# A change to a kernel

A Trainium2 kernel in raw Bass. Each change is traced through the code before it is run; then its result is given, and at the end why.

## The inputs

From the reference program:

~~~python
kernel_name = 'mk_gnn_preln_d2_gnn_r32_42a811'
~~~

The reference program's inputs, by name, type and shape:

~~~text
x: float32 [3125, 256]
src: int32 [50000]
dst: int32 [50000]
edge_attr_64: float32 [50000, 64]
edge_type_64: int32 [50000]
L0_gnn_W1: float32 [320, 256]
L0_gnn_b1: float32 [256]
L0_gnn_W2: float32 [256, 256]
L0_gnn_b2: float32 [256]
L0_gnn_Wg: float32 [320, 256]
L0_gnn_bg: float32 [256]
L0_gnn_gamma: float32 [256]
L0_gnn_beta: float32 [256]
L1_gnn_query_emb: float32 [256]
L1_gnn_Wq: float32 [256, 256]
L1_gnn_bq: float32 [256]
L1_gnn_Wk: float32 [256, 256]
L1_gnn_bk: float32 [256]
L1_gnn_Wv: float32 [256, 256]
L1_gnn_bv: float32 [256]
L1_gnn_rel_w: float32 [64, 64]
L1_gnn_Wo: float32 [256, 256]
L1_gnn_bo: float32 [256]
L1_gnn_gamma: float32 [256]
L1_gnn_beta: float32 [256]
~~~

## The kernel

This version passes the check below. Parts that the changes do not touch are left out, as marked.

~~~python
import concourse.bass as bass
from concourse import mybir
from contextlib import ExitStack
NODES, EDGES, HID, EDGE_DIM, RELS, HEADS = 3125, 50000, 256, 64, 64, 4
P = 128
HEAD = HID // HEADS
CHUNK = 256
CHUNKS = -(-EDGES // CHUNK)
WINDOWS = -(-NODES // P)
WPAD = WINDOWS + WINDOWS % 2
BLOCKS = CHUNKS + WINDOWS - 1
HALF_C = CHUNKS // 2
# ... lines 13 to 15 left out
BIG = 1e30
EPS = 1e-5
SLOTS = 4
EARLY = 13
SHARES = 64
# ... lines 21 to 36 stand in the diff
    ds = bass.ds
    edge_in_tab = nc.dram_tensor("edge_in_tab", (WPAD * P, 2 * HID), f32, kind="Internal").ap()
    kv_tab = nc.dram_tensor("kv_tab", (WPAD * P, KVW), f32, kind="Internal").ap()
    row_tab = nc.dram_tensor("row_tab", (BLOCKS, 2, 2 * CHUNK), bf16, kind="Internal").ap()
    step_tab = nc.dram_tensor("step_tab", (BLOCKS, HEADS, CHUNK + 1), f32, kind="Internal").ap()
    rows_tab = nc.dram_tensor("rows_tab", (2, P, WPAD * HID), f32, kind="Internal").ap()
    ctx = ExitStack()
    with ctx:
        def sem(name):
            return ctx.enter_context(nc.semaphore(name))
        def sems(name, n):
            return [sem(f"{name}{i}") for i in range(n)]
        def sb(where, name, shape, dt):
            return where.enter_context(nc.sbuf_tensor(name, shape, dt))
# ... lines 51 to 53 left out
        iota_node = sb(ctx, "iota_node", [P, P], f32)
        iota_part = sb(ctx, "iota_part", [P, 1], f32)
        eps_col = sb(ctx, "eps_col", [P, 1], f32)
        one_col = sb(ctx, "one_col", [P, 1], f32)
# ... lines 58 to 63 left out
        rel_col = sb(ctx, "rel_col", [P, BLOCKS, 2], f32)
        slot_i = sb(ctx, "slot_i", [1, BLOCKS], i32)
# ... lines 66 to 69 left out
        ht_hi = sb(ctx, "ht_hi", [P, 2, 2, P], f32r)
        ht_lo = sb(ctx, "ht_lo", [P, 2, 2, P], f32r)
# ... lines 72 to 74 left out
        l0 = ExitStack()
        with l0:
            gath = sb(l0, "gath", [P, SLOTS, 2, 2 * HID], f32)
            w_edge_hi = sb(l0, "w_edge_hi", [P, 2 * HID], f32r)
            w_edge_lo = sb(l0, "w_edge_lo", [P, 2 * HID], f32r)
            w2_hi = sb(l0, "w2_hi", [P, 2, HID], f32r)
            w2_lo = sb(l0, "w2_lo", [P, 2, HID], f32r)
            b2_parts = sb(l0, "b2_parts", [2 * SHARES, HID], f32r)
            ea_in = sb(l0, "ea_in", [P, SLOTS, CHUNK], f32)
            ea_parts = sb(l0, "ea_parts", [P, SLOTS, CHUNK], f32r)
            relu_hi = sb(l0, "relu_hi", [P, 2, 2 * CHUNK], f32r)
            relu_lo = sb(l0, "relu_lo", [P, 2, 2 * CHUNK], f32r)
            gate = sb(l0, "gate", [P, 2, 2 * HID], f32)
            gate_in = sb(l0, "gate_in", [P, 2, 2 * HID], f32)
            msg_hi = sb(l0, "msg_hi", [P, 2, 2, HID], f32r)
# ... lines 90 to 95 stand in the diff
            jump = sb(l0, "jump", [HALF_C, 2], f32)
            first_b = sb(l0, "first_b", [HALF_C, 2], f32)
            last_b = sb(l0, "last_b", [HALF_C, 2], f32)
            src_chunk = sb(l0, "src_chunk", [P, CHUNKS, 2], i32)
            ones_c = sb(l0, "ones_c", [P, CHUNK], f32)
            win_f = sb(l0, "win_f", [1, BLOCKS], f32)
            neg_off = sb(l0, "neg_off", [1, BLOCKS], f32)
            pro = ExitStack()
            with pro:
                dst_row = sb(pro, "dst_row", [HALF_B, 2, CHUNK], f32)
                far_row = sb(pro, "far_row", [HALF_B, 2, CHUNK], f32)
                step_row = sb(pro, "step_row", [HALF_B, 2, CHUNK + 1], f32)
# ... lines 108 to 122 left out
            msg = sb(l0, "msg", [P, MSGS, 2 * HID], f32)
        l1 = ExitStack()
        with l1:
# ... lines 126 to 141 left out
            with qt:
                q_tab = sb(qt, "q_tab", [P, WINDOWS, 2, HID], f32r)
                a0 = ExitStack()
                with a0:
                    wqkv_hi = sb(a0, "wqkv_hi", [P, 2, 3 * HID], f32r)
                    wqkv_lo = sb(a0, "wqkv_lo", [P, 2, 3 * HID], f32r)
                    b_qkv_sb = sb(a0, "b_qkv_sb", [P, 3 * HID], f32)
                    qkv_row = sb(a0, "qkv_row", [P, 2, KVW + HID], f32)
# ... lines 150 to 155 stand in the diff
                    s_row = sb(a1, "s_row", [P, CHUNK], f32)
                    carry = sb(a1, "carry", [HEADS, 2, BATCH], f32)
                    carry_col = sb(a1, "carry_col", [P, 2], f32)
                    top = sb(a1, "top", [HEADS, 2], f32)
                    factor = sb(a1, "factor", [P, HEADS], f32)
                    weight_col = sb(a1, "weight_col", [P, 2, 2, ROWS], f32)
                    weighted = sb(a1, "weighted", [P, 2, 2, VALW], f32)
                    hot1 = sb(a1, "hot1", [P, 2, 2, P], f32)
# ... lines 164 to 180 left out
        def kept(slot, first, n):
            if slot < KEEP - 12:
                return kept_more[:, slot, :].rearrange("p (i f) -> p i f", i=2)[:, :, first:first + n]
            at = slot - (KEEP - 12)
# ... lines 185 to 191 stand in the diff
        pool_step, consts, act_consts = sem("pool_step"), sem("consts"), sem("act_consts")
        d_step, a_step = sem("d_step"), sem("a_step")
        counted, cumulated, sel_ready, rows_ready, off_ready, cols_ready, meta_ready = (
            sem(n) for n in ("counted", "cumulated", "sel_ready", "rows_ready", "off_ready", "cols_ready", "meta_ready"))
        w_hi_done, w_lo_done, wqkv_hi_done, wqkv_lo_done, bo_hi_done, bo_lo_done = (
            sem(n) for n in ("w_hi_done", "w_lo_done", "wqkv_hi_done", "wqkv_lo_done", "bo_hi_done", "bo_lo_done"))
        var_done, std_done, norm_done = sem("var_done"), sem("std_done"), sem("norm_done")
        h_done, ht_ready, ht_hi_done, ht_lo_done, proj_ready, row_ready = (
            sem(n) for n in ("h_done", "ht_ready", "ht_hi_done", "ht_lo_done", "proj_ready", "row_ready"))
        row_stored = sems("row_stored", 2)
        gath_in, ea_arrived = sems("gath_in", SLOTS), sems("ea_arrived", SLOTS)
        idx_done, ea_hi_done, ea_lo_done, z_ready, relu_hi_done, relu_lo_done, gate_done, core_ready = (
            sem(n) for n in ("idx_done", "ea_hi_done", "ea_lo_done", "z_ready", "relu_hi_done", "relu_lo_done",
                             "gate_done", "core_ready"))
# ... lines 206 to 211 stand in the diff
            sem(n) for n in ("h2_done", "ht2_ready", "ht2_hi_done", "ht2_lo_done", "qkv_ready", "qkv_done",
                             "q_hi_done", "q_lo_done"))
        kv_stored = sems("kv_stored", 2)
        brow_in, kept_in = sems("brow_in", BROWS), sems("kept_in", BATCH)
        idx1_done, hot_t_done, key_ready, key_copied, query_fetched, query_ready, prod_done, scores_ready = (
            sem(n) for n in ("idx1_done", "hot_t_done", "key_ready", "key_copied", "query_fetched", "query_ready",
                             "prod_done", "scores_ready"))
        far_done, steps_known, steps_out, steps_arrived = sem("far_done"), sem("steps_known"), sem("steps_out"), sems("steps_arrived", 2)
        scores_copied, local_done, ends_done, ends_ready, ran, carried, topped, shrunk, carry_done, carry_ready = (
            sem(n) for n in ("scores_copied", "local_done", "ends_done", "ends_ready", "ran", "carried", "topped", "shrunk",
                             "carry_done", "carry_ready"))
        col_done, forth_done, back_done, max_done, exp_done, factor_done, expt_ready, weights_done, rescaled = (
            sem(n) for n in ("col_done", "forth_done", "back_done", "max_done", "exp_done", "factor_done", "expt_ready",
                             "weights_done", "rescaled"))
        weighted_done, hot1_done, agg_ready, agg_added = (
            sem(n) for n in ("weighted_done", "hot1_done", "agg_ready", "agg_added"))
        rows_saved, rows_back = sems("rows_saved", 2), sem("rows_back")
        v_arrived, y_stored = sems("v_arrived", 2), sem("y_stored")
        ow_in, inv_done, mean_done, mix_done, mt_ready, mt_hi_done, mt_lo_done, o_ready, o_done = (
            sem(n) for n in ("ow_in", "inv_done", "mean_done", "mix_done", "mt_ready", "mt_hi_done", "mt_lo_done",
                             "o_ready", "o_done"))
        x2_normed, x2_scaled, x2_scaled_early, y_early_done, y_late_done = (
            sem(n) for n in ("x2_normed", "x2_scaled", "x2_scaled_early", "y_early_done", "y_late_done"))
        idx_seen, rel_in, rel_done, agg_zero = sem("idx_seen"), sem("rel_in"), sem("rel_done"), sem("agg_zero")
        segments_known = sem("segments_known")
        def after(engine, signal, n):
            if not isinstance(n, int) or n > 0:
                engine.wait_ge(signal, n)
        def pipeline(engine, stages, count, body, straight=False):
            rounds = count // body
            def step(k, u):
                for stage, lag in stages:
                    if isinstance(k, int) and not 0 <= body * k + u - lag < count:
                        continue
                    stage(k + (u - lag) // body, (u - lag) % body)
            peeled = -(-max(lag for _, lag in stages) // body) + 1
            for k in range(peeled):
                for u in range(body):
                    step(k, u)
            if straight:
                for k in range(peeled, rounds):
                    for u in range(body):
                        step(k, u)
            else:
                with engine.Fori(peeled, rounds) as k:
                    for u in range(body):
                        step(k, u)
# ... lines 259 to 277 stand in the diff
        block = ctx.enter_context(nc.Block())
        @block.sync
        def _(sp):
            for kind, array in enumerate((src, dst, etype)):
                sp.dma_start(nat_i[:, kind, :, :], array[0:CHUNKS, :].rearrange("(g p) e -> p g e", g=2)).then_inc(nat_in, 16)
            with nc.allow_non_contiguous_dma(reason="one number a chunk"):
                sp.dma_start(ends_i[:, 2, :], dst[1:CHUNKS + 1, 0:1].rearrange("(g p) o -> p (g o)", g=2)).then_inc(nat_in, 16)
# ... lines 285 to 288 left out
            for half in range(2):
                rows = slice(half * EDGE_DIM, (half + 1) * EDGE_DIM)
                sp.dma_start(w_edge[rows, 0:HID], w1[HID:HID + EDGE_DIM, :]).then_inc(w_in, 16)
                sp.dma_start(w_edge[rows, HID:], wg[HID:HID + EDGE_DIM, :]).then_inc(w_in, 16)
# ... lines 293 to 302 left out
            for r in range(2):
                for h in range(HEADS):
                    sp.dma_start(step_tab[r * HALF_B:(r + 1) * HALF_B, h, :], step_row[:, r, :]).then_inc(steps_out, 16)
            def store_rows(k, q):
# ... lines 307 to 314 stand in the diff
                    sp.dma_start(ea_in[half * EDGE_DIM:(half + 1) * EDGE_DIM, slot, :], chunk).then_inc(ea_arrived[slot], 16)
            chunks_and_blocks(sp, [(load_edges, 0, CHUNKS)])
            sp.wait_ge(sum_added, BLOCKS)
            sp.dma_start(wqkv_sb, wqkv.rearrange("(c p) n -> p c n", p=P)).then_inc(rel_in, 16)
# ... lines 319 to 321 left out
            def store_keys_values(k, q):
                w = 2 * k + q
                sp.wait_ge(qkv_done, w + 1)
                sp.dma_start(kv_tab[ds(w * P, P), :], qkv_row[:, q, 0:KVW]).then_inc(kv_stored[q], 16)
# ... lines 326 to 335 left out
            def load_block_row(k, q):
                b = KEEP * k + q
                slot = q % BROWS
                after(sp, hot_t_done, b - BROWS + 1)
                for half in range(2):
                    sp.dma_start(block_row[half * RELS:(half + 1) * RELS, slot, :, :].rearrange("p k e -> p (k e)"),
                                 row_tab[ds(b, 1), half, :].to_broadcast([RELS, 2 * CHUNK])).then_inc(brow_in[slot], 16)
            def load_steps(k, q):
                if q % BATCH == 0:
                    g, half = 2 * k + q // BATCH, q // BATCH
                    after(sp, max_done, g - 1)
                    sp.dma_start(steps_in[0:ROWS, half, :], step_tab[ds(KEEP * k + q, BATCH), :, :].rearrange("b h e -> (b h) e")).then_inc(steps_arrived[half], 16)
# ... lines 348 to 360 left out
            for w in range(WINDOWS):
                rows = min(P, NODES - w * P)
# ... lines 363 to 369 left out
        def _(pool):
            steps = [0]
            def step(ins):
                steps[0] += 1
                ins.then_inc(pool_step, 1)
                pool.wait_ge(pool_step, steps[0])
# ... lines 376 to 472 left out
            g.tensor_tensor(xs_back[:], xs_back[:], ln1_sb[:, 1:2, :].to_broadcast([P, WINDOWS, HID]), ALU.add).then_inc(beta1_added, 1)
            pool.wait_ge(inv_done, 1)
            for w in range(WINDOWS):
                heads = agg[:, w, :].rearrange("p (h d) -> p h d", h=HEADS)[:, :, 0:HEAD]
                g.tensor_tensor(heads, heads, inv[:, w, :].unsqueeze(2).to_broadcast([P, HEADS, HEAD]), ALU.mult).then_inc(mean_done, 1)
            pool.wait_ge(beta1_added, 1)
            for w in range(EARLY + 1):
                if w < EARLY:
                    pool.wait_ge(x2_normed, w + 1)
                    g.tensor_tensor(hs_back[:, w, :], hs_back[:, w, :], ln1_sb[:, 0, :], ALU.mult).then_inc(x2_scaled_early, 1)
                if w >= 1:
                    pool.wait_ge(x2_scaled_early, w)
                    g.tensor_tensor(hs_back[:, w - 1, :], hs_back[:, w - 1, :], xs_back[:, w - 1, :], ALU.add).then_inc(y_early_done, 1)
        @block.scalar
        def _(act):
# ... lines 488 to 491 left out
            s.copy(w_node_hi[:], w_node[:]).then_inc(w_hi_done, 1)
            s.copy(w_edge_hi[:], w_edge[:]).then_inc(w_hi_done, 1)
            s.copy(w2_hi[:], w2_sb[:]).then_inc(w_hi_done, 1)
            s.copy(b2_parts[:], b2_sb[:]).then_inc(w_hi_done, 1)
            def normed(done):
                def stage(k, q):
                    w = 2 * k + q
                    s.activation(hs[:, ds(w, 1), :].rearrange("p o f -> p (o f)"),
                                 xs[:, ds(w, 1), :].rearrange("p o f -> p (o f)"), ACT.Relu,
                                 bias=shift[:, ds(w, 1)], scale=rstd[:, ds(w, 1)]).then_inc(done, 1)
                return stage
            def high_rows(k, q):
# ... lines 504 to 506 left out
                s.copy(ht_hi[:, q, :, :], bank[q][:, 0:HID].rearrange("p (c n) -> p c n", c=2)).then_inc(ht_hi_done, 1)
            def far_rows(k, q):
                if isinstance(k, int) and k == 0 and q == 0:
                    act.wait_ge(meta_ready, 1)
                    s.mul(far_row[:].rearrange("p r e -> p (r e)"), bank[2][0:HALF_B, :], FAR_APART).then_inc(far_done, 1)
            act.wait_ge(var_done, 1)
# ... lines 513 to 552 stand in the diff
            s.activation(std[:], mean_var[:, :, 1], ACT.Sqrt, bias=eps_col[:]).then_inc(std_done, 1)
            act.wait_ge(norm_done, 2)
            def norm_messages(k, q):
                w = 2 * k + q
                rows = hs[:, ds(w, 1), :].rearrange("p o f -> p (o f)")
                s.activation(rows, rows, ACT.Identity, bias=shift[:, ds(w, 1)], scale=rstd[:, ds(w, 1)]).then_inc(n1_done, 1)
            pipeline(act, [(norm_messages, 0)], WPAD, 2, straight=True)
            act.wait_ge(var_done, 3)
            s.activation(std[:], mean_var[:, :, 1], ACT.Sqrt, bias=eps_col[:]).then_inc(std_done, 1)
# ... lines 562 to 575 left out
            def high_parts(k, q):
# ... lines 577 to 580 left out
                s.mul(q_tab[:, ds(w, 1), 0, :].rearrange("p o f -> p (o f)"), qkv_row[:, q, KVW:], 1 / HEAD ** 0.5).then_inc(q_hi_done, 1)
            pipeline(act, [(enhance, 1), (normed(h2_done), 0), (high_parts, 3)], WPAD, 2)
            def fetch_query(k, q):
# ... lines 584 to 586 left out
                s.copy(q_now[:, q % 2, :, :].rearrange("p t f -> p (t f)"),
                       q_tab[:, ds(w, 1), :, :].rearrange("p o t f -> p (o t f)")).then_inc(query_fetched, 1)
            def copy_keys(k, q):
                b = KEEP * k + q
                act.wait_ge(key_ready, b + 1)
                s.copy(kept(q, 0, CHUNK), bank[q % 2][:].rearrange("p (c e) -> p c e", c=2)).then_inc(key_copied, 1)
            def copy_scores(k, q):
                if q % BATCH == BATCH - 1:
# ... lines 595 to 597 left out
                    s.copy(s_row[:], bank[4][:, 0:CHUNK]).then_inc(scores_copied, 1)
            def exponents(k, q):
# ... lines 600 to 606 left out
            def copy_weights(k, q):
                if q % BATCH == BATCH - 1:
                    g, half = 2 * k + q // BATCH, q // BATCH
                    act.wait_ge(expt_ready, g + 1)
                    after(act, weighted_done, BATCH * (g - 1))
# ... lines 612 to 618 stand in the diff
            def deviation(n, some):
                act.wait_ge(var_done, n)
                s.activation(std[:, some], mean_var[:, some, 1], ACT.Sqrt, bias=eps_col[:]).then_inc(std_done, 1)
            def norm_output(w):
                s.activation(hs_back[:, w, :], hs_back[:, w, :], ACT.Identity, bias=shift[:, w:w + 1], scale=rstd[:, w:w + 1]).then_inc(x2_normed, 1)
            for w in range(WINDOWS):
                act.wait_ge(mt_ready, w + 1)
                after(act, o_ready, w - 1)
                s.copy(ht_hi[:, w % 2, :, :], bank[w % 2][:, 0:HID].rearrange("p (c n) -> p c n", c=2)).then_inc(mt_hi_done, 1)
# ... lines 628 to 641 left out
        def _(dve):
            v = nc.vector
            steps = [0]
            def step(ins):
                steps[0] += 1
                ins.then_inc(d_step, 1)
                dve.wait_ge(d_step, steps[0])
# ... lines 649 to 655 left out
            v.scalar_tensor_tensor(count[:], in0=ends_w[:, 1, :], scalar=1.0, in1=ends_w[:, 0, :], op0=ALU.add, op1=ALU.subtract).then_inc(counted, 1)
            v.scalar_tensor_tensor(jump[:], in0=ends_w[:, 2, :], scalar=-1.0, in1=ends_w[:, 1, :], op0=ALU.add, op1=ALU.subtract).then_inc(counted, 1)
# ... lines 658 to 674 left out
            v.tensor_tensor(w_node_lo[:], w_node[:], w_node_hi[:], ALU.subtract).then_inc(w_lo_done, 1)
            v.tensor_tensor(w_edge_lo[:], w_edge[:], w_edge_hi[:], ALU.subtract)
            v.tensor_tensor(b2_parts[SHARES:, :], b2_sb[SHARES:, :], b2_parts[SHARES:, :], ALU.subtract)
            v.tensor_tensor(w2_lo[:], w2_sb[:], w2_hi[:], ALU.subtract).then_inc(w_lo_done, 1)
# ... lines 679 to 689 left out
            def scale_and_shift(n, some=slice(0, WPAD)):
                dve.wait_ge(std_done, n)
                step(v.reciprocal(rstd[:, some], std[:, some]))
                v.scalar_tensor_tensor(shift[:, some], in0=mean_var[:, some, 0], scalar=-1.0, in1=rstd[:, some], op0=ALU.mult, op1=ALU.mult).then_inc(norm_done, 1)
# ... lines 694 to 705 left out
            v.tensor_scalar(row_b[:, :, 1, 1, :], types, float(RELS), None, ALU.add)
            v.tensor_copy(row_b[:, :, 0, 0, :], dst_row[:])
            v.tensor_copy(row_b[:, :, 1, 0, :], dst_row[:]).then_inc(meta_ready, 1)
            def low_rows(k, q):
                w = 2 * k + q
                dve.wait_ge(ht_hi_done, w + 1)
                v.tensor_tensor(ht_lo[:, q, :, :], bank[q][:, 0:HID].rearrange("p (c n) -> p c n", c=2), ht_hi[:, q, :, :],
                                ALU.subtract).then_inc(ht_lo_done, 1)
            def add_bias(k, q):
                w = 2 * k + q
                dve.wait_ge(proj_ready, w + 1)
                if not isinstance(w, int) or w >= 2:
# ... lines 718 to 758 stand in the diff
                                    (low_message, 3, BLOCKS), (add_sums, 4, BLOCKS)])
            dve.wait_ge(sum_added, BLOCKS)
            statistics(hs)
            scale_and_shift(2)
            def scale(k, q):
                w = 2 * k + q
                dve.wait_ge(n1_done, w + 1)
                rows = hs[:, ds(w, 1), :].rearrange("p o f -> p (o f)")
                v.tensor_tensor(rows, rows, ln0_sb[:, 0, :], ALU.mult).then_inc(scaled_done, 1)
# ... lines 768 to 786 left out
            def qkv_bias(k, q):
# ... lines 788 to 796 left out
                v.tensor_tensor(qkv_row[:, q, KVW:], bank[4 + q][:, 0:HID], b_qkv_sb[:, 2 * HID:], ALU.add).then_inc(qkv_done, 1)
            def low_parts(k, q):
                w = 2 * k + q
                if isinstance(w, int) and w >= WINDOWS:
                    return
                dve.wait_ge(q_hi_done, w + 1)
                hi, lo = (q_tab[:, ds(w, 1), t, :].rearrange("p o f -> p (o f)") for t in range(2))
                v.scalar_tensor_tensor(lo, in0=qkv_row[:, q, KVW:], scalar=1 / HEAD ** 0.5, in1=hi,
                                       op0=ALU.mult, op1=ALU.subtract).then_inc(q_lo_done, 1)
            dve.wait_ge(consts, 2)
            pipeline(dve, [(low_enhanced, 0), (qkv_bias, 1), (low_parts, 2)], WPAD, 2)
            def one_hot_t(k, q):
# ... lines 809 to 815 stand in the diff
                b = KEEP * k + q
                dve.wait_ge(key_copied, b + 1)
                dve.wait_ge(query_ready, b + 1)
                v.tensor_tensor(kept(q, 0, CHUNK), bank[2 + q % 2][:].rearrange("p (c e) -> p c e", c=2), kept(q, 0, CHUNK), ALU.mult).then_inc(prod_done, 1)
            def local_maxima(k, q):
# ... lines 821 to 826 left out
                v.tensor_tensor_scan(m_row[0:ROWS, 0, :], steps_in[0:ROWS, half, 0:CHUNK], s_row[0:ROWS, :], -BIG, ALU.add, ALU.max)
                v.tensor_tensor_scan(m_row[0:ROWS, 1, ::-1], steps_in[0:ROWS, half, CHUNK:0:-1], s_row[0:ROWS, ::-1], -BIG, ALU.add, ALU.max).then_inc(local_done, 1)
# ... lines 829 to 833 left out
            def running_maxima(k, q):
# ... lines 835 to 842 left out
                v.tensor_tensor_scan(run_max[:, half, 1, BATCH - 1::-1], through[:, 1, ds(first, BATCH)], bank[5][0:HEADS, 2 * BATCH - 1:BATCH - 1:-1],
                                     -BIG, ALU.add, ALU.max).then_inc(ran, 1)
# ... lines 845 to 856 left out
                v.tensor_scalar(top[:, 1:2], run_max[:, half, 0, 0:1], top[:, 0:1], follows[:, ds(first, 1)], ALU.subtract, ALU.mult).then_inc(shrunk, 1)
                dve.wait_ge(shrunk, g + 1)
                v.tensor_scalar(shrink[0:HEADS, :], ident[0:HEADS, 0:HEADS], top[:, 1:2], None, ALU.mult).then_inc(carry_done, 1)
            def segment_maxima(k, q):
# ... lines 861 to 868 left out
                v.tensor_tensor_scan(m_row[0:ROWS, 1, ::-1], steps_in[0:ROWS, half, CHUNK:0:-1], m_row[0:ROWS, 0, ::-1], carry_col[0:ROWS, 1:2], ALU.add, ALU.max).then_inc(back_done, 1)
                dve.wait_ge(back_done, g + 1)
                v.tensor_tensor(m_row[0:ROWS, 0, :], s_row[0:ROWS, :], m_row[0:ROWS, 1, :], ALU.subtract).then_inc(max_done, 1)
            def weight_values(k, q):
                b = KEEP * k + q
                half, turn = q // BATCH, q % BATCH
                dve.wait_ge(weights_done, 2 * k + half + 1)
                after(dve, agg_ready, b - 1)
                v.tensor_tensor(weighted[:, q % 2, :, :].rearrange("p i (h d) -> p i h d", h=HEADS),
                                kept(q, HID, VALW).rearrange("p i (h d) -> p i h d", h=HEADS),
                                weight_col[:, half, :, HEADS * turn:HEADS * (turn + 1)].unsqueeze(3).to_broadcast([P, 2, HEADS, HEADW]),
                                ALU.mult).then_inc(weighted_done, 1)
            def one_hot1(k, q):
# ... lines 882 to 886 left out
            def rescale(k, q):
# ... lines 888 to 893 left out
                rows = agg[:, ds(w, 1), :].rearrange("p o (h d) -> p (o h) d", h=HEADS)
                v.tensor_tensor(rows, rows, factor[:].unsqueeze(2).to_broadcast([P, HEADS, HEADW]), ALU.mult).then_inc(rescaled, 1)
            def add_agg(k, q):
# ... lines 897 to 903 left out
                rows = agg[:, ds(w, 1), :].rearrange("p o f -> p (o f)")
                v.tensor_tensor(rows, rows, bank[6 + q % 2][:, 0:VALW], ALU.add).then_inc(agg_added, 1)
            node_phase_over(dve)
            dve.wait_ge(consts, 2)
            v.tensor_reduce(out=head_of[:, 0:HEADS], in_=ident[:].rearrange("p (j h) -> p h j", h=HEADS), axis=AX.X, op=ALU.add)
            v.tensor_reduce(out=turn_of[:], in_=ident[:, 0:ROWS].rearrange("p (j h) -> p j h", h=HEADS), axis=AX.X, op=ALU.add).then_inc(consts, 1)
# ... lines 910 to 916 stand in the diff
            step(v.tensor_scalar(empty[:], sums, 0.0, None, ALU.is_equal))
            step(v.tensor_tensor(denom[:], sums, empty[:], ALU.add))
            v.reciprocal(inv[:], denom[:]).then_inc(inv_done, 1)
            dve.wait_ge(bo_hi_done, 2)
            v.tensor_tensor(b_o_parts[SHARES:, :], b_o_sb[SHARES:, :], b_o_parts[SHARES:, :], ALU.subtract)
            v.tensor_tensor(wo_lo[:], wo_sb[:], wo_hi[:], ALU.subtract).then_inc(bo_lo_done, 1)
            def mix(w):
# ... lines 924 to 927 left out
                v.scalar_tensor_tensor(heads(mixed[:, w % 2, :]), in0=heads(v_in[:, w % 2, :]), scalar=empty[:, w, 0:1], in1=heads(agg[:, w, :]),
                                       op0=ALU.mult, op1=ALU.add).then_inc(mix_done, 1)
            def low_mixed(w):
                dve.wait_ge(mt_hi_done, w + 1)
                v.tensor_tensor(ht_lo[:, w % 2, :, :], bank[w % 2][:, 0:HID].rearrange("p (c n) -> p c n", c=2),
                                ht_hi[:, w % 2, :, :], ALU.subtract).then_inc(mt_lo_done, 1)
            def add_h(w):
                dve.wait_ge(o_ready, w + 1)
                v.tensor_tensor(hs_back[:, w, :], hs_back[:, w, :], bank[2 + w % 2][:, 0:HID], ALU.add).then_inc(o_done, 1)
# ... lines 937 to 951 left out
            for w in range(EARLY, WINDOWS + 1):
                if w < WINDOWS:
                    dve.wait_ge(x2_normed, w + 1)
                    v.tensor_tensor(hs_back[:, w, :], hs_back[:, w, :], ln1_sb[:, 0, :], ALU.mult).then_inc(x2_scaled, 1)
                if w > EARLY:
                    dve.wait_ge(x2_scaled, w - EARLY)
                    v.tensor_tensor(hs_back[:, w - 1, :], hs_back[:, w - 1, :], xs_back[:, w - 1, :], ALU.add).then_inc(y_late_done, 1)
        @block.tensor
        def _(pe):
            def mm(out_, lhs, rhs, start, stop):
                return nc.tensor.matmul(out_, lhsT=lhs, rhs=rhs, start=start, stop=stop)
# ... lines 963 to 1005 left out
            def transpose_rows(rows, source_done, freed, ready):
                def stage(k, q):
                    w = 2 * k + q
                    pe.wait_ge(source_done, w + 1)
                    after(pe, freed, w - 1)
                    for c in range(2):
                        last = tr(bank[q][:, c * P:(c + 1) * P], rows[:, w, c * P:(c + 1) * P], c == 0, c == 1)
                    last.then_inc(ready, 1)
                return stage
            def three_products(to, q, hi, lo, cols, stop=True):
                for c in range(2):
                    mm(to, ht_hi[:, q, c, :], hi[:, c, cols], c == 0, False)
                    mm(to, ht_hi[:, q, c, :], lo[:, c, cols], False, False)
                    last = mm(to, ht_lo[:, q, c, :], hi[:, c, cols], False, stop and c == 1)
# ... lines 1020 to 1022 left out
                pe.wait_ge(ht_lo_done, w + 1)
                after(pe, row_ready, w - 1)
                three_products(bank[4 + q][:], q, w_node_hi, w_node_lo, slice(0, 2 * HID)).then_inc(proj_ready, 1)
            pe.wait_ge(w_lo_done, 2)
            pipeline(pe, [(transpose_rows(hs, h_done, ht_lo_done, ht_ready), 0), (project_nodes, 1)], WPAD, 2, straight=True)
# ... lines 1028 to 1068 stand in the diff
            pe.wait_ge(rel_in, 4 * 16)
            def project_qkv(k, q):
                w = 2 * k + q
                pe.wait_ge(ht2_lo_done, w + 1)
                after(pe, qkv_done, w - 1)
# ... lines 1074 to 1076 left out
            pipeline(pe, [(transpose_rows(hs, h2_done, ht2_lo_done, ht2_ready), 0), (project_qkv, 1)], WPAD, 2, straight=True)
# ... lines 1078 to 1080 left out
            def keys_and_queries(k, q):
# ... lines 1082 to 1085 left out
                for c in range(2):
                    to = bank[q % 2][:, c * CHUNK:(c + 1) * CHUNK]
# ... lines 1088 to 1093 left out
                for c in range(2):
                    to = bank[2 + q % 2][:, c * CHUNK:(c + 1) * CHUNK]
                    for t in range(2):
                        last = mm(to, q_now[:, q % 2, t, c * P:(c + 1) * P], hot_t(q)[:, 0, :], t == 0, t == 1)
                last.then_inc(query_ready, 1)
            def add_heads(k, q):
                b = KEEP * k + q
                g, turn = 2 * k + q // BATCH, q % BATCH
# ... lines 1102 to 1110 left out
            def ends_of_rows(k, q):
                if q % BATCH == BATCH - 1:
# ... lines 1113 to 1115 left out
                    mm(bank[5][:, 0:2 * BATCH], head_of[:], row_ends[:].rearrange("p i j -> p (i j)"), True, True).then_inc(ends_ready, 1)
            def carry_to_rows(k, q):
                if q % BATCH == BATCH - 1:
# ... lines 1119 to 1121 left out
                    mm(bank[5][:, 40:40 + HEADS], first_hot[:], shrink[:], True, True).then_inc(carry_ready, 1)
            def weights_to_columns(k, q):
# ... lines 1124 to 1130 left out
            def aggregate(k, q):
                b = KEEP * k + q
                pe.wait_ge(hot1_done, b + 1)
                pe.wait_ge(weighted_done, b + 1)
                after(pe, agg_added, b - 1)
                for i in range(2):
# ... lines 1137 to 1143 stand in the diff
            for w in range(WINDOWS + 2):
                if w < WINDOWS:
                    q = w % 2
                    pe.wait_ge(mix_done, w + 1)
                    after(pe, mt_lo_done, w - 1)
# ... lines 1149 to 1151 left out
                if w >= 2:
# ... lines 1153 to 1155 left out
                    to = bank[2 + q][:, 0:HID]
                    three_products(to, q, wo_hi, wo_lo, slice(0, HID), stop=False)
                    mm(to, share[:], b_o_parts[:], False, True).then_inc(o_ready, 1)
def kernel(x, src, dst, edge_attr_64, edge_type_64, L0_gnn_W1, L0_gnn_b1, L0_gnn_W2, L0_gnn_b2, L0_gnn_Wg, L0_gnn_bg,
# ... lines 1160 to 1165 left out
    def rows(a, n, fill):
# ... lines 1167 to 1201 left out
~~~

## The check

Each version is built for the chip and then run in the instruction-level simulator with its race detector on. The run must end, and the outputs must be finite and agree with the reference within bounds. A version can fail by a data race, a semaphore race, a deadlock, NaN or inf, wrong values, a read of memory that it has not written, or a refusal by the build. The simulator fills memory that was never written with NaN and refuses most reads of bytes that still belong to an earlier tile.

## Change 1, to the kernel above

~~~diff
--- before.py
+++ after.py
@@ -21,16 +21,16 @@
 HEADW = HEAD + 1
 VALW = HEADS * HEADW
 KVW = HID + VALW
-BATCH = 11
+BATCH = 10
 BATCHES = BLOCKS // BATCH
 ROWS = BATCH * HEADS
 KEEP = 2 * BATCH
-BROWS = 2
+BROWS = 4
 MSGS = 32
 LATE = WINDOWS - 1
 FIRST_COL = HEADS * BATCH - 2
 FAR_APART = 2.0 ** 100
-assert CHUNKS % 2 == 0 and CHUNKS % (2 * SLOTS) == SLOTS and MSGS % SLOTS == 0 and MSGS > LATE + 4 and BLOCKS % KEEP == 0 and KEEP % BROWS == 0
+assert CHUNKS % (2 * SLOTS) == SLOTS and MSGS % SLOTS == 0 and MSGS > LATE + 4 and BLOCKS % KEEP == 0 and KEEP % BROWS == 0
 def build(nc, x, src, dst, etype, ea, w1, wg, b_cat, w2, b2, ln0, query_col, wqkv, b_qkv, rel, wo, b_o, ln1, out):
     f32, i32, f32r, bf16 = mybir.dt.float32, mybir.dt.int32, mybir.dt.float32r, mybir.dt.bfloat16
     ALU, ACT, AX = mybir.AluOpType, mybir.ActivationFunctionType, mybir.AxisListType
@@ -90,6 +90,7 @@
             msg_lo = sb(l0, "msg_lo", [P, 2, 2, HID], f32r)
             dist = sb(l0, "dist", [P, 2, 2, P], f32)
             hot = sb(l0, "hot", [P, 2, 2, P], f32r)
+            hot_late = sb(l0, "hot_late", [P, 2, 2, P], f32)
             ends_i = sb(l0, "ends_i", [HALF_C, 3, 2], i32)
             ends_w = sb(l0, "ends_w", [HALF_C, 3, 2], f32)
             count = sb(l0, "count", [HALF_C, 2], f32)
@@ -150,6 +151,7 @@
                 a1 = ExitStack()
                 with a1:
                     kept_more = sb(a1, "kept_more", [P, KEEP - 12, 2 * KVW], f32)
+                    hot_more = sb(a1, "hot_more", [P, 2, 2, CHUNK], f32r)
                     idx1 = sb(a1, "idx1", [P, 2, BATCH, 2], i32)
                     block_row = sb(a1, "block_row", [P, BROWS, 2, CHUNK], bf16)
                     q_now = sb(a1, "q_now", [P, 2, 2, HID], f32r)
@@ -185,7 +187,9 @@
             rows = (xs if at < 6 else hs)[:].rearrange("p w f -> p (w f)")
             return rows[:, (at % 6) * 2 * KVW:(at % 6 + 1) * 2 * KVW].rearrange("p (i f) -> p i f", i=2)[:, :, first:first + n]
         def hot_t(turn):
-            return (ht_hi if turn % 2 == 0 else ht_lo)[:].rearrange("p q c n -> p (q c n)").rearrange("p (k e) -> p k e", k=2)
+            if turn % 4 >= 2:
+                return hot_more[:, turn % 2, :, :]
+            return (ht_hi if turn % 4 == 0 else ht_lo)[:].rearrange("p q c n -> p (q c n)").rearrange("p (k e) -> p k e", k=2)
         m_row, through = ln0_sb, ends_row
         bank = [ctx.enter_context(nc.psum_tensor(f"bank{i}", [P, 512], f32)) for i in range(8)]
         nat_in, x_in, w_in, lw_in, row_out = sem("nat_in"), sem("x_in"), sem("w_in"), sem("lw_in"), sem("row_out")
@@ -206,6 +210,7 @@
         gate_ready, gate_added, msg_done, msg_hi_done, msg_lo_done, dist_done, hot_done, sum_ready, sum_added = (
             sem(n) for n in ("gate_ready", "gate_added", "msg_done", "msg_hi_done", "msg_lo_done", "dist_done", "hot_done",
                              "sum_ready", "sum_added"))
+        hot_late_done = sem("hot_late_done")
         beta_added, beta1_added, n1_done, scaled_done, x1_done = (
             sem(n) for n in ("beta_added", "beta1_added", "n1_done", "scaled_done", "x1_done"))
         h2_done, ht2_ready, ht2_hi_done, ht2_lo_done, qkv_ready, qkv_done, q_hi_done, q_lo_done = (
@@ -259,19 +264,10 @@
             for u in range(max(lag for _, lag in stages)):
                 step(rounds, u)
         def chunks_and_blocks(engine, stages):
-            def step(k, u):
+            for u in range(max(count + lag for _, lag, count in stages)):
                 for stage, lag, count in stages:
-                    if isinstance(k, int) and not 0 <= MSGS * k + u - lag < count:
-                        continue
-                    stage(k + (u - lag) // MSGS, (u - lag) % MSGS)
-            rounds = CHUNKS // MSGS
-            for u in range(MSGS):
-                step(0, u)
-            with engine.Fori(1, rounds) as k:
-                for u in range(MSGS):
-                    step(k, u)
-            for u in range(max(count + lag for _, lag, count in stages) - rounds * MSGS):
-                step(rounds, u)
+                    if 0 <= u - lag < count:
+                        stage(u - lag)
         def node_phase_over(engine):
             for q in range(2):
                 engine.wait_ge(kv_stored[q], 16 * (WPAD // 2))
@@ -307,8 +303,8 @@
                 sp.wait_ge(row_ready, 2 * k + q + 1)
                 sp.dma_start(edge_in_tab[ds((2 * k + q) * P, P), :], node_row[:, q, :]).then_inc(row_stored[q], 16)
             pipeline(sp, [(store_rows, 0)], WPAD, 2)
-            def load_edges(k, q):
-                c, slot = MSGS * k + q, q % SLOTS
+            def load_edges(c):
+                slot = c % SLOTS
                 after(sp, ea_lo_done, c - SLOTS + 1)
                 chunk = ea[ds(c, 1), :, :].rearrange("o d e -> (o d) e")
                 for half in range(2):
@@ -513,40 +509,35 @@
             s.activation(std[:], mean_var[:, :, 1], ACT.Sqrt, bias=eps_col[:]).then_inc(std_done, 1)
             act.wait_ge(norm_done, 1)
             pipeline(act, [(normed(h_done), 0), (far_rows, 2), (high_rows, 1)], WPAD, 2)
-            def split_edges(k, q):
-                c, slot = MSGS * k + q, q % SLOTS
-                act.wait_ge(ea_arrived[slot], 32 * ((MSGS // SLOTS) * k + q // SLOTS + 1))
+            def split_edges(c):
+                slot = c % SLOTS
+                act.wait_ge(ea_arrived[slot], 32 * (c // SLOTS + 1))
                 after(act, z_ready, c - SLOTS + 1)
                 s.copy(ea_parts[:, slot, :], ea_in[:, slot, :]).then_inc(ea_hi_done, 1)
-            def relu_inner(k, q):
-                c = MSGS * k + q
+            def relu_inner(c):
                 act.wait_ge(z_ready, c + 1)
                 after(act, core_ready, c - 1)
-                s.activation(relu_hi[:, q % 2, :], bank[q % 2][:], ACT.Relu).then_inc(relu_hi_done, 1)
-            def gates(k, q):
-                c = MSGS * k + q
+                s.activation(relu_hi[:, c % 2, :], bank[c % 2][:], ACT.Relu).then_inc(relu_hi_done, 1)
+            def gates(c):
                 act.wait_ge(gate_added, c + 1)
                 after(act, msg_done, c - 1)
-                s.activation(gate[:, q % 2, :], gate_in[:, q % 2, :], ACT.Sigmoid).then_inc(gate_done, 1)
-            def high_message(k, q):
-                b = MSGS * k + q
+                s.activation(gate[:, c % 2, :], gate_in[:, c % 2, :], ACT.Sigmoid).then_inc(gate_done, 1)
+            def high_message(b):
                 m = act.value_load(slot_i[0:1, ds(b, 1)], min_val=0, max_val=MSGS - 1)
-                act.wait_ge(msg_done, min(b, CHUNKS - 1) + 1 if isinstance(b, int) else b + 1)
+                act.wait_ge(msg_done, b + 1)
                 after(act, sum_ready, b - 1)
-                s.copy(msg_hi[:, q % 2, :, :].rearrange("p i f -> p (i f)"), msg[:, ds(m, 1), :].rearrange("p o f -> p (o f)")).then_inc(msg_hi_done, 1)
-            def distances(k, q):
-                b = MSGS * k + q
+                s.copy(msg_hi[:, b % 2, :, :].rearrange("p i f -> p (i f)"), msg[:, ds(m, 1), :].rearrange("p o f -> p (o f)")).then_inc(msg_hi_done, 1)
+            def distances(b):
                 after(act, hot_done, b - 1)
                 for i in range(2):
-                    last = s.activation(dist[:, q % 2, i, :], iota_node[:], ACT.Square, bias=rel_col[:, ds(b, 1), i], scale=-1.0)
+                    last = s.activation(dist[:, b % 2, i, :], iota_node[:], ACT.Square, bias=rel_col[:, ds(b, 1), i], scale=-1.0)
                 last.then_inc(dist_done, 1)
-            def one_hot(k, q):
-                b = MSGS * k + q
+            def one_hot(b):
                 act.wait_ge(dist_done, b + 1)
                 after(act, sum_ready, b - 1)
-                s.activation(hot[:, q % 2, :, :], dist[:, q % 2, :, :], ACT.Relu, bias=one_col[:], scale=-1.0).then_inc(hot_done, 1)
-            chunks_and_blocks(act, [(split_edges, 0, CHUNKS), (one_hot, 4, BLOCKS), (distances, 3, BLOCKS), (relu_inner, 2, CHUNKS),
-                                    (high_message, 4, BLOCKS), (gates, 3, CHUNKS)])
+                s.activation(hot[:, b % 2, :, :], dist[:, b % 2, :, :], ACT.Relu, bias=one_col[:], scale=-1.0).then_inc(hot_done, 1)
+            chunks_and_blocks(act, [(split_edges, 0, CHUNKS), (one_hot, 4, CHUNKS), (distances, 3, CHUNKS), (relu_inner, 2, CHUNKS),
+                                    (high_message, 4, CHUNKS), (gates, 3, CHUNKS)])
             act.wait_ge(rel_in, 4 * 16)
             s.copy(wqkv_hi[:], wqkv_sb).then_inc(wqkv_hi_done, 1)
             act.wait_ge(var_done, 2)
@@ -612,7 +603,7 @@
                     s.copy(weight_col[:, half, :, :], bank[5][:, P:3 * P].rearrange("p (i r) -> p i r", i=2)[:, :, 0:ROWS]).then_inc(weights_done, 1)
             node_phase_over(act)
             act.wait_ge(q_lo_done, WINDOWS)
-            pipeline(act, [(fetch_query, 0), (copy_keys, 1), (copy_scores, 3), (copy_weights, 7), (exponents, 6)], BLOCKS, KEEP)
+            pipeline(act, [(fetch_query, 0), (copy_keys, 1), (copy_scores, 2), (copy_weights, 6), (exponents, 5)], BLOCKS, KEEP)
             act.wait_ge(ow_in, 4 * 16)
             s.copy(b_o_parts[:], b_o_sb[:]).then_inc(bo_hi_done, 1)
             s.copy(wo_hi[:], wo_sb[:]).then_inc(bo_hi_done, 1)
@@ -718,41 +709,41 @@
                     dve.wait_ge(row_stored[q], 16 * k)
                 v.tensor_tensor(node_row[:, q, :], bank[4 + q][:], b_cat_sb[:], ALU.add).then_inc(row_ready, 1)
             pipeline(dve, [(low_rows, 0), (add_bias, 1)], WPAD, 2)
-            def low_edges(k, q):
-                c, slot = MSGS * k + q, q % SLOTS
+            def low_edges(c):
+                slot = c % SLOTS
                 dve.wait_ge(ea_hi_done, c + 1)
                 rows = slice(EDGE_DIM, 2 * EDGE_DIM)
                 v.tensor_tensor(ea_parts[rows, slot, :], ea_in[rows, slot, :], ea_parts[rows, slot, :], ALU.subtract).then_inc(ea_lo_done, 1)
-            def low_relu(k, q):
-                c = MSGS * k + q
+            def low_relu(c):
                 dve.wait_ge(relu_hi_done, c + 1)
-                v.scalar_tensor_tensor(relu_lo[:, q % 2, :], in0=bank[q % 2][:], scalar=0.0, in1=relu_hi[:, q % 2, :],
+                v.scalar_tensor_tensor(relu_lo[:, c % 2, :], in0=bank[c % 2][:], scalar=0.0, in1=relu_hi[:, c % 2, :],
                                        op0=ALU.max, op1=ALU.subtract).then_inc(relu_lo_done, 1)
-            def add_gate(k, q):
-                c = MSGS * k + q
+            def add_gate(c):
                 dve.wait_ge(gate_ready, c + 1)
-                v.tensor_tensor(gate_in[:, q % 2, :].rearrange("p (i f) -> p i f", i=2),
-                                bank[2 + q % 2][:].rearrange("p (i f) -> p i f", i=2), gath[:, q % SLOTS, :, HID:],
+                v.tensor_tensor(gate_in[:, c % 2, :].rearrange("p (i f) -> p i f", i=2),
+                                bank[2 + c % 2][:].rearrange("p (i f) -> p i f", i=2), gath[:, c % SLOTS, :, HID:],
                                 ALU.add).then_inc(gate_added, 1)
-            def message(k, q):
-                c = MSGS * k + q
+            def message(c):
                 dve.wait_ge(core_ready, c + 1)
                 dve.wait_ge(gate_done, c + 1)
                 after(dve, msg_lo_done, c - MSGS + LATE + 1)
-                v.tensor_tensor(msg[:, q, :], bank[4 + q % 2][:], gate[:, q % 2, :], ALU.mult).then_inc(msg_done, 1)
-            def low_message(k, q):
-                b = MSGS * k + q
+                v.tensor_tensor(msg[:, c % MSGS, :], bank[4 + c % 2][:], gate[:, c % 2, :], ALU.mult).then_inc(msg_done, 1)
+            def low_message(b):
+                if b >= CHUNKS:
+                    for i in range(2):
+                        last = v.tensor_scalar(hot_late[:, b % 2, i, :], iota_node[:], rel_col[:, b, i:i + 1], None, ALU.is_equal)
+                    last.then_inc(hot_late_done, 1)
+                    return
                 m = dve.value_load(slot_i[0:1, ds(b, 1)], min_val=0, max_val=MSGS - 1)
                 dve.wait_ge(msg_hi_done, b + 1)
-                v.tensor_tensor(msg_lo[:, q % 2, :, :].rearrange("p i f -> p (i f)"), msg[:, ds(m, 1), :].rearrange("p o f -> p (o f)"),
-                                msg_hi[:, q % 2, :, :].rearrange("p i f -> p (i f)"), ALU.subtract).then_inc(msg_lo_done, 1)
-            def add_sums(k, q):
-                b = MSGS * k + q
+                v.tensor_tensor(msg_lo[:, b % 2, :, :].rearrange("p i f -> p (i f)"), msg[:, ds(m, 1), :].rearrange("p o f -> p (o f)"),
+                                msg_hi[:, b % 2, :, :].rearrange("p i f -> p (i f)"), ALU.subtract).then_inc(msg_lo_done, 1)
+            def add_sums(b):
                 w = dve.value_load(win_i[0:1, ds(b, 1)], min_val=0, max_val=WINDOWS - 1)
                 dve.wait_ge(sum_ready, b + 1)
                 after(dve, sum_added, b)
                 rows = hs[:, ds(w, 1), :].rearrange("p o f -> p (o f)")
-                v.tensor_tensor(rows, rows, bank[6 + q % 2][:, 0:HID], ALU.add).then_inc(sum_added, 1)
+                v.tensor_tensor(rows, rows, bank[6 + b % 2][:, 0:HID], ALU.add).then_inc(sum_added, 1)
             dve.wait_ge(steps_out, 2 * HEADS * 16)
             dve.wait_ge(row_out, 32)
             chunks_and_blocks(dve, [(message, 3, CHUNKS), (low_relu, 2, CHUNKS), (add_gate, 2, CHUNKS), (low_edges, 0, CHUNKS),
@@ -809,7 +800,7 @@
                 b = KEEP * k + q
                 slot = q % BROWS
                 dve.wait_ge(brow_in[slot], 32 * ((KEEP // BROWS) * k + q // BROWS + 1))
-                after(dve, query_ready, b - 1)
+                after(dve, query_ready, b - 3)
                 v.tensor_scalar(hot_t(q).rearrange("p k e -> p (k e)"), block_row[:, slot, :, :].rearrange("p k e -> p (k e)"),
                                 iota_part[:], None, ALU.is_equal).then_inc(hot_t_done, 1)
             def products(k, q):
@@ -910,7 +901,7 @@
             dve.wait_ge(consts, 3)
             dve.wait_ge(segments_known, 1)
             dve.wait_ge(agg_zero, 1)
-            pipeline(dve, [(one_hot_t, 0), (products, 1), (weight_values, 18), (one_hot1, 18), (rescale, 20), (add_agg, 20), (local_maxima, 3),
+            pipeline(dve, [(one_hot_t, 0), (products, 2), (weight_values, 17), (one_hot1, 17), (rescale, 19), (add_agg, 19), (local_maxima, 3),
                            (running_maxima, 4), (segment_maxima, 5)], BLOCKS, KEEP)
             dve.wait_ge(agg_added, BLOCKS)
             sums = agg[:].rearrange("p w (h d) -> p w h d", h=HEADS)[:, :, :, HEAD:].rearrange("p w h o -> p w (h o)")
@@ -1028,41 +1019,49 @@
             pe.wait_ge(row_ready, WPAD)
             pe.wait_ge(act_consts, 1)
             pe.wait_ge(far_done, 1)
-            def edge_inputs(k, q):
-                c, slot = MSGS * k + q, q % SLOTS
-                pe.wait_ge(gath_in[slot], 32 * ((MSGS // SLOTS) * k + q // SLOTS + 1))
+            def edge_inputs(c):
+                slot = c % SLOTS
+                pe.wait_ge(gath_in[slot], 32 * (c // SLOTS + 1))
                 pe.wait_ge(ea_lo_done, c + 1)
                 for m in range(2):
-                    to = bank[q % 2][:, m * CHUNK:(m + 1) * CHUNK]
+                    to = bank[c % 2][:, m * CHUNK:(m + 1) * CHUNK]
                     for i in range(2):
                         tr(to[:, i * P:(i + 1) * P], gath[:, slot, i, m * P:(m + 1) * P], i == 0, False)
                     mm(to, w_edge_hi[:, m * P:(m + 1) * P], ea_parts[:, slot, :], False, False)
                     last = mm(to, w_edge_lo[:, m * P:(m + 1) * P], ea_parts[:, slot, :], False, True)
                 last.then_inc(z_ready, 1)
                 for i in range(2):
-                    to = bank[2 + q % 2][:, i * HID:(i + 1) * HID]
+                    to = bank[2 + c % 2][:, i * HID:(i + 1) * HID]
                     mm(to, ea_parts[:, slot, i * P:(i + 1) * P], w_edge_hi[:, HID:], True, False)
                     last = mm(to, ea_parts[:, slot, i * P:(i + 1) * P], w_edge_lo[:, HID:], False, True)
                 last.then_inc(gate_ready, 1)
-            def core(k, q):
-                pe.wait_ge(relu_lo_done, MSGS * k + q + 1)
+            def core(n):
+                pe.wait_ge(relu_lo_done, n + 1)
                 for i in range(2):
-                    to = bank[4 + q % 2][:, i * HID:(i + 1) * HID]
+                    to = bank[4 + n % 2][:, i * HID:(i + 1) * HID]
                     mm(to, share[:], b2_parts[:], True, False)
                     for c in range(2):
                         tile = slice(c * CHUNK + i * P, c * CHUNK + (i + 1) * P)
-                        mm(to, relu_hi[:, q % 2, tile], w2_hi[:, c, :], False, False)
-                        mm(to, relu_hi[:, q % 2, tile], w2_lo[:, c, :], False, False)
-                        last = mm(to, relu_lo[:, q % 2, tile], w2_hi[:, c, :], False, c == 1)
+                        mm(to, relu_hi[:, n % 2, tile], w2_hi[:, c, :], False, False)
+                        mm(to, relu_hi[:, n % 2, tile], w2_lo[:, c, :], False, False)
+                        last = mm(to, relu_lo[:, n % 2, tile], w2_hi[:, c, :], False, c == 1)
                 last.then_inc(core_ready, 1)
-            def sum_messages(k, q):
-                b = MSGS * k + q
+            def sum_messages(b):
+                if b >= CHUNKS:
+                    m = pe.value_load(slot_i[0:1, b:b + 1], min_val=0, max_val=MSGS - 1)
+                    pe.wait_ge(msg_done, CHUNKS)
+                    pe.wait_ge(hot_late_done, b - CHUNKS + 1)
+                    for i in range(2):
+                        last = mm(bank[6 + b % 2][:, 0:HID], hot_late[:, b % 2, i, :],
+                                  msg[:, ds(m, 1), i * HID:(i + 1) * HID].rearrange("p o f -> p (o f)"), i == 0, i == 1)
+                    last.then_inc(sum_ready, 1)
+                    return
                 pe.wait_ge(msg_lo_done, b + 1)
                 pe.wait_ge(hot_done, b + 1)
-                to = bank[6 + q % 2][:, 0:HID]
+                to = bank[6 + b % 2][:, 0:HID]
                 for i in range(2):
-                    mm(to, hot[:, q % 2, i, :], msg_hi[:, q % 2, i, :], i == 0, False)
-                    last = mm(to, hot[:, q % 2, i, :], msg_lo[:, q % 2, i, :], False, i == 1)
+                    mm(to, hot[:, b % 2, i, :], msg_hi[:, b % 2, i, :], i == 0, False)
+                    last = mm(to, hot[:, b % 2, i, :], msg_lo[:, b % 2, i, :], False, i == 1)
                 last.then_inc(sum_ready, 1)
             chunks_and_blocks(pe, [(edge_inputs, 0, CHUNKS), (sum_messages, 3, BLOCKS), (core, 1, CHUNKS)])
             pe.wait_ge(sum_added, BLOCKS)
@@ -1137,7 +1136,7 @@
                     last = mm(bank[6 + q % 2][:, 0:VALW], hot1[:, q % 2, i, :], weighted[:, q % 2, i, :], i == 0, i == 1)
                 last.then_inc(agg_ready, 1)
             pe.wait_ge(consts, 3)
-            pipeline(pe, [(keys_and_queries, 0), (ends_of_rows, 4), (carry_to_rows, 5), (add_heads, 2), (aggregate, 19), (weights_to_columns, 6)],
+            pipeline(pe, [(keys_and_queries, 0), (ends_of_rows, 3), (carry_to_rows, 4), (add_heads, 1), (aggregate, 17), (weights_to_columns, 5)],
                      BLOCKS, KEEP)
             pe.wait_ge(agg_added, BLOCKS)
             pe.wait_ge(bo_lo_done, 1)
~~~

### Trace

1. Hunks, in order.
 - Constants: BATCH 11 to 10, BROWS 2 to 4, the assert loses one clause.
 - `hot_late`, f32, new in `l0`. `hot_more`, f32r, new in `a1`. `hot_t` gets four turns.
 - `hot_late_done` is new. `chunks_and_blocks` is fully unrolled, with stages of one argument.
 - `load_edges` and the ACT stages take `c` or `b`. ACT's `one_hot`, `distances` and `high_message` count CHUNKS instead of BLOCKS.
 - ACT layer-1 lags: scores 2, weights 6, exponents 5.
 - DVE stages take one argument, and `low_message` gets a late branch.
 - `one_hot_t` waits `query_ready` b-3. DVE lags: products 2, weights 17, sums 19.
 - PE stages take one argument, and `sum_messages` gets a late branch with a register load.
 - PE lags: heads 1, ends 3, carry 4, aggregate 17, columns 5.

2. Constants. CHUNKS = 196, WINDOWS = 25, BLOCKS = 220, KEEP = 20, ROWS = 40, BATCHES = 22. The assert: 196 % 8 = 4 = SLOTS, 32 % 4 = 0, 32 > 28, 220 % 20 = 0, 20 % 4 = 0. `kept` puts slots 0..7 in `kept_more` and 8..19 at `at` 0..11, and six rows of 1032 floats = 6192 stay below 26 * 256 = 6656. `step_tab[ds(...,BATCH)]` gives 40 rows, equal to ROWS.

3. Space. `kept_more` goes from 41280 to 33024 bytes a partition, `hot_more` adds 4096 and `block_row` adds 2048, so `a1` shrinks. `hot_late` adds 2048 to `l0`. The printed `l0` buffers come to about 134,500 bytes. The printed `ctx` buffers, with `xs` and `hs` at 26,624 each as `kept` implies, come to about 60,500. Usable space is about 208 KiB = 212,992, leaving some 18 KB for the unprinted buffers. The exact total cannot be formed; the growth is small.

4. Unrolled edge loop, values. The old c was 32k + q. `32 * ((MSGS // SLOTS) * k + q // SLOTS + 1)` equals `32 * (c // SLOTS + 1)`: c = 0 gives 32, c = 37 gives 320, c = 195 gives 1568, all as before. `msg[:, c % MSGS]` and the parities match because 32 is even. Order within a step and lags are unchanged. Pool's gather is in unprinted lines.

5. Do the smaller counts starve a wait? `msg_lo_done`, `msg_hi_done`, `hot_done` and `dist_done` now end at 196. `message` asks `msg_lo_done` for c - 7, at most 188. `sum_messages` asks them for b + 1 only with b < 196. `sum_ready` and `sum_added` still reach 220, because both branches increment `sum_ready` and `add_sums` counts BLOCKS. None of the printed waits asks for more than it gets.

6. Late branch, write to read. At b = 196 (u = 199) DVE writes `hot_late[:, 0]` in two instructions, the second incrementing `hot_late_done`. PE waits for `b - CHUNKS + 1` = 1. VectorE is strict FIFO, so the increment covers both halves. Operands: f32 iota, an f32 [P,1] pointer scalar, f32 output, all SBUF; legal.

7. Could DVE overwrite `hot_late[:, 0]` at b = 198 while PE still reads 196? DVE runs `low_message(198)` at u = 201, after `add_sums(196)` at u = 200, which did `dve.wait_ge(sum_ready, b + 1)` with 197. PE's read of 196 is therefore complete. The last, b = 219, follows `add_sums(217)` alike.

8. Banks 6 and 7. Formerly `msg_lo_done` b + 1 implied `add_sums(b-2)`. `hot_late_done` has the same place on DVE: `low_message(196)` comes after `add_sums(194)`, the previous reader of bank 6. PE matmuls complete in order.

9. Is `rel_col` visible to DVE, and `slot_i` to PE? The writers are not printed. ACT's `distances` read `rel_col`, leading to `hot_done`, PE, `sum_ready`, and DVE's wait; DVE thus stands behind whatever ACT waited for. PE has waited on `msg_lo_done` from DVE, which loads `slot_i` itself. Both are ordered transitively.

10. Late message slots. A block's chunk is at least b - 24, so late blocks use chunks 172..195, distinct modulo 32. `pe.wait_ge(msg_done, CHUNKS)` covers all of them, and no `message` follows 195. The matmul is f32 by f32, 256 columns, start at i = 0. Exact fp32 replaces the hi/lo sum, and `is_equal` gives the same 0/1 as relu(1 - d²) on integers. Later layers overlay `msg` and `hot_late` behind `sum_added` at BLOCKS on the printed engines. The values hold.

11. Four hot turns. q = 0, 1, 2, 3 use `ht_hi`, `ht_lo`, `hot_more[:,0]`, `hot_more[:,1]`, and 20 % 4 = 0 keeps the turn across rounds. Reusing b - 4's buffer needs `query_ready` b - 3, as written. The row slot: SP waits `hot_t_done` b - 3, and DVE waits `32 * (5k + q // 4 + 1)`; b = 4 asks 64, b = 20 asks 192, b = 219 asks 32 * 55. One load pair per semaphore is in flight.

12. Suspicion: `products` moved to lag 2. Formerly `one_hot_t(b)` followed `products(b-2)` on DVE, so `hot_t_done` implied that bank 2 + b % 2 was free. Now `products(b-2)` follows `one_hot_t(b)` in the same DVE step. However `add_heads` moved to lag 1, so `add_heads(b-2)`, which consumes the product, sits at PE step b - 1 ahead of `keys_and_queries(b)`. Its wait line is unprinted, but its operand is that product, and the product in turn waited `key_copied` b - 1. Both banks are free.

13. Does lag 1 deadlock? PE at step b + 1 blocks in `add_heads(b)` for `products(b)`, at DVE step b + 2. DVE needs `one_hot_t(b+2)` (`query_ready` b - 1, met) and all of DVE step b + 1: `add_agg(b-18)` needs `aggregate(b-18)` at PE step b - 1; `weight_values(b-16)` needs weights copied at ACT step b - 1 at the latest. Both lie behind PE. `copy_keys(b)` at ACT step b + 1 needs only `key_ready` b + 1. No cycle.

14. The batch chain, T = 10g + 9. `add_heads(T)` PE T+1, `copy_scores` ACT T+2, `local_maxima` DVE T+3, `ends_of_rows` PE T+3, `running_maxima` DVE T+4, `carry_to_rows` PE T+4, `segment_maxima` DVE T+5, `exponents` ACT T+5, `weights_to_columns` PE T+5, `copy_weights` ACT T+6. PE's step T+5 first needs `products(T+4)` at DVE T+6, fed by `copy_keys(T+4)`, which stands before `exponents` in ACT step T+5. `ends_of_rows` precedes `add_heads` in PE step T+3, and DVE step T+3 needs only keys up to T+1. The chain moves.

15. Weights and sums. The first `weight_values` of the batch, b = T-9, is at DVE T+8, after ACT T+6. `copy_weights` waits `weighted_done` 10(g-1), exactly batch g-2's last block. `aggregate(b)` and `weight_values(b)` share step b+17; `agg_added` b-1 comes from `add_agg(b-2)`, also DVE b+17. A kept slot is refilled for b+20, three steps after its last read at b+17; the refill's wait is unprinted.

16. Bank 4 and bank 5. `add_heads(T+1)` restarts bank 4 at PE T+2 beside `copy_scores(T)` at ACT T+2; its guard is unprinted, and ACT can reach that copy without PE going further. Bank 5: PE step T+7 waits for ACT's fetch T+7, after `copy_weights(T)`, so the next ends at T+13 are clear.

17. Pipeline ends. Max lags 6, 19 and 17 give 2 peeled rounds of 20, the loop runs 2..10, and the tail's integer test drops blocks past 219.

18. Weighing. No fault followed from the printed lines. The riskiest new access is PE's rewrite of the query bank with `products` delayed; `(add_heads, 1)` ahead of the next-but-one keys closes it. Remaining doubt lies in unprinted Pool lines and waits. The forecast is that the version should pass.

Verdict before the run: it passes the check (chance of passing: 77 in 100).

### Result

The version passed the check. It also gave the right result on a Trainium2 chip.

## Why change 1 passed

A near version read memory that it had not written, or went out of bounds:

~~~text
RuntimeError: Attempt to read data for sbuf tensor relu_lo (id: 39) accessed memory that's uninitialized
~~~

From that version to this one:

~~~diff
--- before.py
+++ after.py
@@ -1036,14 +1036,14 @@
                     last = mm(to, ea_parts[:, slot, i * P:(i + 1) * P], w_edge_lo[:, HID:], False, True)
                 last.then_inc(gate_ready, 1)
-            def core(c):
-                pe.wait_ge(relu_lo_done, c + 1)
+            def core(n):
+                pe.wait_ge(relu_lo_done, n + 1)
                 for i in range(2):
-                    to = bank[4 + c % 2][:, i * HID:(i + 1) * HID]
+                    to = bank[4 + n % 2][:, i * HID:(i + 1) * HID]
                     mm(to, share[:], b2_parts[:], True, False)
                     for c in range(2):
                         tile = slice(c * CHUNK + i * P, c * CHUNK + (i + 1) * P)
-                        mm(to, relu_hi[:, c % 2, tile], w2_hi[:, c, :], False, False)
-                        mm(to, relu_hi[:, c % 2, tile], w2_lo[:, c, :], False, False)
-                        last = mm(to, relu_lo[:, c % 2, tile], w2_hi[:, c, :], False, c == 1)
+                        mm(to, relu_hi[:, n % 2, tile], w2_hi[:, c, :], False, False)
+                        mm(to, relu_hi[:, n % 2, tile], w2_lo[:, c, :], False, False)
+                        last = mm(to, relu_lo[:, n % 2, tile], w2_hi[:, c, :], False, c == 1)
                 last.then_inc(core_ready, 1)
             def sum_messages(b):
~~~

The riskiest rewrite is `core`: the stage argument now shares a function with the inner loop `for c in range(2)`. The passing version names the chunk `n`. So `relu_hi[:, n % 2, tile]` and `relu_lo[:, n % 2, tile]` pick the chunk's slot, while `w2_hi[:, c, :]` and `tile` keep the contraction half. `bank[4 + n % 2]` stays right for both `i`.

The near version called the argument `c` too. Inside the loop, `c % 2` was then the half. At `core(0)`, the second half read slot 1, although `pe.wait_ge(relu_lo_done, c + 1)`, evaluated before the loop, had waited only for chunk 0.

Slot 1 of `relu_lo` is certainly empty then. On DVE, `message(0)` (lag 3) precedes `low_relu(1)` (lag 2) in the same step and waits `core_ready` 1, which `core(0)` itself must give. The message naming `relu_lo` fits. `relu_hi` slot 1 is read just before and was not reported.

For `i = 1` the near version would also send every chunk to `bank[5]`; no run shows that. The rule comes from the code: Python rebinds the argument.

The trace in hindsight. The forecast was right. The deciding place was not reached: step 4 carries the edge stages over with "the parities match because 32 is even", which is true, but it never sets the argument of `core` against the inner `c`. Step 18 then names another access as the riskiest. Steps 3, 9, 12, 15 and 16 rest partly on left-out lines; the pass settles that the space suffices and, in the simulator, that those guards hold, and the chip run gave the right result too.

To carry over. When a stage's arguments are renamed while unrolling, check each new name against the loop variables inside the body, and run the first trip to see which slot every index then picks.
